# A change to a kernel

A Trainium2 kernel in Tile. Each change is traced through the code before it is run; then its result is given, and at the end why.

## The inputs

From the reference program:

~~~python
kernel_name = 'mk_gnn_resnorm_d4_gnn_r16_a76f2f'
~~~

The reference program's inputs, by name, type and shape:

~~~text
x: float32 [6250, 256]
src: int32 [100000]
dst: int32 [100000]
edge_attr_128: float32 [100000, 128]
edge_weight: float32 [100000]
L0_gnn_W: float32 [256, 256]
L0_gnn_b: float32 [256]
L1_gnn_W1: float32 [256, 256]
L1_gnn_b1: float32 [256]
L1_gnn_W2: float32 [256, 256]
L1_gnn_b2: float32 [256]
L1_gnn_eps: float32 []
L1_gnn_gamma: float32 [256]
L1_gnn_beta: float32 [256]
L2_gnn_eps: float32 [1]
L2_gnn_W1: float32 [256, 256]
L2_gnn_b1: float32 [256]
L2_gnn_g1: float32 [256]
L2_gnn_be1: float32 [256]
L2_gnn_W2: float32 [256, 256]
L2_gnn_b2: float32 [256]
L2_gnn_g2: float32 [256]
L2_gnn_be2: float32 [256]
L3_gnn_w_W: float32 [256, 256]
L3_gnn_w_b: float32 [256]
L3_gnn_ew_W: float32 [128, 256]
L3_gnn_ew_b: float32 [256]
L3_gnn_a_W: float32 [768, 1]
L3_gnn_a_b: float32 [1]
~~~

## The kernel

This version passes the check below. Parts that the changes do not touch are left out, as marked.

~~~python
import math
import concourse.bass as bass
import concourse.tile as tile
from concourse import mybir
from concourse.masks import make_identity
FT = mybir.dt.float32
I32 = mybir.dt.int32
AF = mybir.ActivationFunctionType
OP = mybir.AluOpType
AX = mybir.AxisListType
DVE = mybir.EngineType.DVE
PSUM = bass.MemoryType.PSUM
DRAM = bass.MemoryType.DRAM
P = 128
N = 6250
D = 256
DK = D // P
E = 100000
DE = 128
NB = -(-N // P)
EC = E // P
ET = E - P * EC
NCOL = EC + 1
REG = 16
T = -(-((E + 127 * NB) // P) // REG) * REG
TCH = -(-T // P)
GRP = 4
LN_EPS = 1e-5
SLOPE = 0.2
NEG = -1e30
IN_RANGE = "block numbers are clamped to 0..NB-1 on the chip"
F32R = mybir.dt.float32r
BF16 = mybir.dt.bfloat16
F16 = mybir.dt.float16
I16 = mybir.dt.int16
GT = -(-E // (P * P))
GF = E // (P * P)
STRETCHES = [(0, NCOL, 0, 17)]
# ... lines 39 to 45 stand in the diff
def _windows(rows):
    p = rows / N
    out = []
    for c0, c1, t0, n in STRETCHES:
        lo, hi = [], []
        for d in range(NB + 1):
            e = E * _below(d)
            past = min(max(e - c0 * P, 0.0), (c1 - c0) * P)
            sd = (past * p * (1 - p) + p * p * e * (1 - _below(d))) ** 0.5
            at = p * min(max(e - c0 * P, -1e9), 1e9)
            lo.append(0 if d == 0 else at - SURE * sd)
            hi.append(0 if d == 0 else at + SURE * sd)
        for t in range(n):
            ds = [d for d in range(NB) if lo[d] <= 128 * t + 127 and hi[d + 1] > 128 * t]
            out.append((ds[0], ds[-1] + 1) if ds else (NB - 1, NB))
    return out
def _d_tiles(b):
    p = _below(b + 1) - _below(b)
    return math.ceil((E * p + SURE * (E * p * (1 - p)) ** 0.5) / P)
WINDOWS = [_windows(min(P, N - b * P)) for b in range(NB)]
W_MAX = max(hi - lo for w in WINDOWS for lo, hi in w)
FIRST = 20
NA = NB - FIRST
D_TILES = [0] * H1 + [_d_tiles(b) for b in range(H1, NB)]
D_FIRST = [sum(D_TILES[:b]) for b in range(NB)]
D_ROOM = [E] * H1 + [P * t for t in D_TILES[H1:]]
TD = sum(D_TILES)
D_PAD = P * max(D_TILES)
W0 = 2 * D
W3 = D + 2
AWAY = -1e38
CHUNK = 6
PLACED = 192
NONE = N // 2
def _placed(c):
    p, q = (N - (NB - 1) * P) / N, P / N
    lo = p * c * P - 4 * (p * c * P) ** 0.5
    hi = q * (c + 1) * P + 4 * (q * (c + 1) * P) ** 0.5
    return max(0, math.floor(lo / P)), math.floor(hi / P) + 1
IN = [_placed(c) for c in range(PLACED)]
T_PLACED = max(hi for lo, hi in IN)
class Ctx:
    pass
def rows_of(b):
    return min(P, N - b * P)
def make_consts(k):
    nc, c = k.nc, k.const
    k.ident = c.tile([P, P], FT, name="ident")
    make_identity(nc, k.ident)
    k.iota_row = c.tile([P, P], FT, name="iota_row")
    nc.gpsimd.iota(k.iota_row, pattern=[[1, P]], base=0, channel_multiplier=0,
                   allow_small_or_imprecise_dtypes=True)
    k.iota_p = c.tile([P, 1], FT, name="iota_p")
    nc.gpsimd.iota(k.iota_p, pattern=[[0, 1]], base=0, channel_multiplier=1,
                   allow_small_or_imprecise_dtypes=True)
    k.eps = c.tile([P, 1], FT, name="eps")
    nc.vector.memset(k.eps, LN_EPS)
def bcast_row(k, pool, vec, n, name):
    t = pool.tile([P, n], FT, name=name)
    k.nc.sync.dma_start(t, bass.AP(tensor=vec.tensor, offset=vec.offset, ap=[[0, P], [1, n]]))
    return t
def column(k, pool, vec, n, name):
    t = pool.tile([P, n], FT, name=name)
    with k.nc.allow_non_contiguous_dma(reason="a bias vector"):
        k.nc.sync.dma_start(t, bass.AP(tensor=vec.tensor, offset=vec.offset, ap=[[1, P], [P, n]]))
    return t
def weight(k, pool, w, rows, cols, name):
    t = pool.tile([P, rows // P, cols], FT, name=name)
    k.nc.sync.dma_start(t, w.rearrange("(c p) m -> p c m", p=P))
    return t
# ... lines 116 to 132 left out
    before = k.psum.tile([P, NB], FT, name="ps_a")
    nc.tensor.matmul(before, k.upper, cnt, start=True, stop=True)
# ... lines 135 to 188 left out
def edge_scores(k, pool, attr, ew_w, ew_b, a_w, out):
    nc = k.nc
    w = weight(k, pool, ew_w, DE, D, "ew_w")
# ... lines 192 to 194 left out
    def chunk(at, n_e, cols, dst):
# ... lines 196 to 219 left out
        nc.scalar.copy(dst, pt[:n_e, :cols])
# ... lines 221 to 223 left out
        at = pool.tile([P, step, DE], FT, name="at", bufs=3)
        nc.sync.dma_start(at[:, :n, :], full[:, c0:c0 + n, :])
        chunk(at, P, n, out[:, c0:c0 + n])
    at = pool.tile([P, step, DE], FT, name="at", bufs=3)
    nc.sync.dma_start(at[:ET, 0, :], attr[P * EC:E, :])
    chunk(at, ET, 1, out[:ET, EC:NCOL])
def blocks_of(k, bt_row, t0):
    _, v = k.nc.values_load_multi_w_load_instructions(
# ... lines 232 to 234 left out
def aggregate(k, table, width, idx, loc, scale, bt_row, prepare=None):
    nc = k.nc
    nc.vector.memset(k.acc, 0.0)
    with k.tc.tile_pool(name="gather", bufs=1) as pool:
        for t0 in range(0, T, REG):
            blk = blocks_of(k, bt_row, t0)
            if prepare is not None:
                prepare(t0, blk)
            for t in range(t0, t0 + REG):
# ... lines 244 to 248 left out
                if scale is None:
# ... lines 250 to 255 left out
                a = k.acc[:, bass.ds(blk[t - t0], 1), :width]
# ... lines 257 to 267 left out
def transposed(k, dst, src):
    pt = k.psum.tile([P, DK, P], FT, name="ps_a")
    for j in range(DK):
        k.nc.tensor.transpose(pt[:, j, :], src[:, j * P:(j + 1) * P], k.ident)
    k.nc.scalar.copy(dst, pt)
# ... lines 273 to 286 left out
def groups():
    for b0 in range(0, NB, GRP):
        yield b0, min(GRP, NB - b0)
def linear_table(k, pool, w, b, table):
    nc = k.nc
    w_raw = weight(k, pool, w, D, D, "w_raw")
    w_t = pool.tile([P, DK, D], FT, name="w_t")
    for o in range(DK):
        transposed(k, w_t[:, :, o * P:(o + 1) * P], w_raw[:, o, :])
# ... lines 296 to 304 left out
def finish_l0(k, pool, table):
    for b in range(NB):
        y = pool.tile([P, D], FT, name="y0", bufs=3)
        k.nc.vector.tensor_add(y, k.x[:, b, :], k.acc[:, b, :D])
        layernorm(k, pool, k.x[:, b, :], y)
        store_block(k, table, b, k.x[:, b, :])
def finish_l1(k, pool, a, table):
    nc = k.nc
    w1 = weight(k, pool, a["L1_gnn_W1"], D, D, "w1")
    w2 = weight(k, pool, a["L1_gnn_W2"], D, D, "w2")
# ... lines 315 to 319 left out
    for b0, n in groups():
        z_t = pool.tile([P, DK, GRP * P], FT, name="z_t", bufs=2)
        for i in range(n):
            z = pool.tile([P, D], FT, name="z1", bufs=3)
            nc.vector.scalar_tensor_tensor(z, k.x[:, b0 + i, :], eps1, k.acc[:, b0 + i, :D],
                                           op0=OP.mult, op1=OP.add)
            transposed(k, z_t[:, :, i * P:(i + 1) * P], z)
        y_t = pool.tile([P, DK, GRP * P], FT, name="y_t", bufs=2)
        for o in range(DK):
            py = k.psum.tile([P, GRP * P], FT, name="ps_b")
            times_t(k, py[:, :n * P], w1, z_t[:, :, :n * P], o)
# ... lines 331 to 357 left out
def finish_l2(k, pool, a):
    nc = k.nc
    w1 = weight(k, pool, a["L2_gnn_W1"], D, D, "w1")
    w2 = weight(k, pool, a["L2_gnn_W2"], D, D, "w2")
# ... lines 362 to 367 left out
    def linear(c, b0, n, w, rhs_t, bias, stats):
        valid = min(N, (b0 + n) * P) - b0 * P
        for o in range(DK):
            py = k.psum.tile([P, GRP * P], FT, name="ps_b")
# ... lines 372 to 375 left out
    def normed(b0, n, scale, shift):
        y_t = pool.tile([P, DK, GRP * P], FT, name="y_t", bufs=2)
# ... lines 378 to 381 left out
    for c, (b0, n) in enumerate(groups()):
        h_t = pool.tile([P, DK, GRP * P], FT, name="z_t", bufs=2)
        for i in range(n):
            h = pool.tile([P, D], FT, name="z1", bufs=3)
            nc.vector.scalar_tensor_tensor(h, k.x[:, b0 + i, :], eps1, k.acc[:, b0 + i, :D],
# ... lines 387 to 390 left out
    for c, (b0, n) in enumerate(groups()):
        linear(c, b0, n, w2, normed(b0, n, scale, shift), b2, st[1])
    scale, shift = batchnorm(k, pool, st[1], g2, be2, "2")
    for b0, n in groups():
# ... lines 395 to 403 left out
def rows_everywhere(k, dst, src):
    for b0, n in groups():
        pb = k.psum.tile([P, GRP * P], FT, name="ps_a")
# ... lines 407 to 409 left out
        k.nc.scalar.copy(dst[:, b0 * P:(b0 + n) * P], pb[:, :n * P])
def attention_nodes(k, pool, a, table, sj_table, si):
    nc = k.nc
    w = weight(k, pool, a["L3_gnn_w_W"], D, D, "w1")
# ... lines 414 to 423 left out
        z = pool.tile([P, D], FT, name="z1", bufs=3)
# ... lines 425 to 474 left out
def finish_l3(k, pool, out):
    nc = k.nc
    for b in range(NB):
        x = k.x[:, b, :]
        rs = pool.tile([P, 1], FT, name="rs", bufs=3)
        nc.vector.tensor_scalar(rs, k.acc[:, b, D:], 1e-30, None, op0=OP.max)
        nc.vector.reciprocal(rs, rs)
        o = pool.tile([P, D], FT, name="o3", bufs=3)
        nc.vector.tensor_scalar(o, k.acc[:, b, :D], rs, None, op0=OP.mult)
# ... lines 484 to 495 left out
    at = shift + GF * P * P
# ... lines 497 to 499 left out
def to_columns(k, psum, dst, src):
    for g0 in range(0, GT, 4):
# ... lines 502 to 506 left out
        k.nc.scalar.copy(dst[:, g0 * P:g0 * P + w], pt[:, :w])
class Slots:
# ... lines 509 to 518 left out
        self.before = pool.tile([P, P], F16, name="before")
        nc.vector.tensor_scalar(self.before, k.iota_row, k.iota_p, None, op0=OP.is_gt)
# ... lines 521 to 541 left out
    def counts(self, oh):
        nc, rows = self.k.nc, self.ROWS
        self.cnt = [self.psum.tile([P, 512], FT, name="ps_rk", bufs=3) for _ in range(2)]
# ... lines 545 to 570 left out
        nc.tensor.matmul(rk, self.before, oh, start=True, stop=False)
# ... lines 572 to 587 left out
class Scores:
    STEP = 12
    def __init__(self, k, pool, psum, attr, ew_w, ew_b, a_w, out, ready):
# ... lines 591 to 596 left out
        with k.tc.tile_pool(name="score_in", bufs=1) as tmp:
# ... lines 598 to 624 left out
        self.at, self.a_t = {}, {}
# ... lines 626 to 628 left out
        at = self.at[c] = self.pool.tile([P, self.STEP, DE], FT, name="at", bufs=2)
# ... lines 630 to 635 left out
    def turn(self, pool, i):
        c0, n, n_e = self.units[i]
        at, off = (self.at[EC], 0) if c0 == EC else (self.at[c0 // self.STEP * self.STEP], c0 % self.STEP)
# ... lines 639 to 643 left out
        self.k.nc.scalar.copy(a_t[:, :w_all], pa[:, :w_all])
# ... lines 645 to 676 left out
class Placed:
    def __init__(self, k, pool, psum, slots, rec, out):
# ... lines 679 to 681 left out
        self.at = pool.tile([P, PLACED], FT, name="place")
# ... lines 683 to 693 left out
        self.acc, self.rhs = {}, {}
    def halves(self, f, c0, c1):
        x, hi, lo = self.rec[:, c0:c1, f], self.v[:, c0:c1, f], self.v[:, c0:c1, f + 2]
        self.k.nc.scalar.copy(hi, x)
# ... lines 698 to 707 left out
        slot = []
# ... lines 709 to 714 left out
    def use(self, c0):
        nc = self.k.nc
        rhs, slot = self.rhs.pop(c0)
        for j in range(4):
            lo, hi = IN[c0 + j]
            for t in range(lo, hi):
                cols = [c for c, (l, h) in enumerate(IN) if l <= t < h]
                if c0 + j == cols[0]:
                    self.acc[t] = self.psum.tile([P, NB, 6], FT, name="ps_rk", bufs=3)
                nc.tensor.matmul(self.acc[t].rearrange("p b f -> p (b f)"), slot[j][:, (t - lo) * P:(t - lo + 1) * P],
                                 rhs[:, j, :, :].rearrange("p b f -> p (b f)"), start=(c0 + j == cols[0]),
                                 stop=(c0 + j == cols[-1]))
                if c0 + j == cols[-1]:
                    acc = self.acc.pop(t)
                    nc.scalar.copy(self.out[:, :, t, :], acc[:, :, 0:4])
                    nc.vector.tensor_add(self.out[:, :, t, 2:], self.out[:, :, t, 2:], acc[:, :, 4:6])
# ... lines 731 to 745 left out
def halves(k, hi, lo, x):
    k.nc.scalar.copy(hi.bitcast(F32R), x)
    k.nc.vector.tensor_sub(lo.bitcast(F32R), x, hi)
def load_block(k, pool, table, b, name="xb", bufs=3):
    t = pool.tile([P, D], FT, name=name, bufs=bufs)
    n = rows_of(b)
    if n < P:
        k.nc.vector.memset(t, 0.0)
    k.nc.sync.dma_start(t[:n, :], table[b * P:b * P + n, :])
    return t
# ... lines 756 to 777 left out
def most_pairs(d0, d1):
# ... lines 779 to 785 left out
    every = [count(d) for d in range(0, H1, 4)]
    return max(n for n, _ in every), max(n for _, n in every)
class Pairs:
    def __init__(self, k, pool, b, d0, d1, loc, rel):
        self.b, self.d0, self.d1 = b, d0, d1
        self.tiles = [t for t in range(S_TILES) if WINDOWS[b][t][0] < d1 and WINDOWS[b][t][1] > d0]
# ... lines 792 to 800 left out
        self.at, o = {}, 0
# ... lines 802 to 827 left out
        self.at, o = [], 0
# ... lines 829 to 833 left out
        assert all(self.of(d) for d in blocks)
# ... lines 835 to 837 left out
def by_source(k, pool, psum, hot, h, table, width, idx, loc, rel, load, finish, scale=None):
    nc = k.nc
    near = [Near(b, h) for b in range(NB)]
    units = [(b, q) for b in range(NB) for q in range(len(near[b].quads))]
    nn, nf = max(v.n for v in near), S_TILES - min(v.n for v in near)
    pairs = max(v.pairs for v in near)
    exact = scale is not None
    sides, far, sums, later = {}, {}, {}, []
    def open_block(b):
        v, s = near[b], b * S_TILES
# ... lines 848 to 873 left out
    def build(i):
        b, q = units[i]
        v = near[b]
# ... lines 877 to 884 left out
            steps = [(t, x) for t in v.of(d) for x in by_s]
            for m, (t, x) in enumerate(steps):
                o = (v.at[t] + d) * P
                nc.tensor.matmul(pa[:, j * P:(j + 1) * P], od[:, o:o + P], x[:, t, :], start=(m == 0),
                                 stop=(m == len(steps) - 1))
        a = pool.tile([P, 4, P], FT if exact else F32R, name="a_hi", bufs=4)
        nc.scalar.copy(a[:, :n, :].rearrange("p j s -> p (j s)"), pa[:, :n * P])
        return a
    def product(ps, a, row, start, stop):
        if exact:
            nc.tensor.matmul(ps, a, row, start=start, stop=stop)
        else:
            sum_halves(k, ps, a, row, start, stop)
    def use(i, a):
        b, q = units[i]
        v = near[b]
        if q == 0:
            sums[b] = psum.tile([P, D], FT, name="ps_g", bufs=2)
        ps, m, n_q = sums[b], S_TILES - v.n, len(v.quads)
        if later:
            later.pop(0)()
        for j in range(q * m // n_q, (q + 1) * m // n_q):
            g = pool.tile([P, width], FT, name="g", bufs=16 if exact else 8)
            col = b * S_TILES + v.n + j
            gather(k, g, table, idx[:, col:col + 1])
            product(ps, far[b][j], g, j == 0, False)
        ds = v.quads[q]
        for j, d in enumerate(ds):
            product(ps, a[:, j, :], hot(d), False, q == n_q - 1 and j == len(ds) - 1)
        if q == n_q - 1:
            later.extend(finish(b, ps))
            del sides[b], far[b], sums[b]
    with k.tc.manual_schedule():
        open_block(0)
        stages(len(units), 2, build, use)
        for f in later:
            f()
def direct_l0(k, pool, psum, a, hot, table, idx, loc, rel, keep, out_rows, out_x):
    nc = k.nc
    made = {}
    more = pool.tile([P, H0 - FIRST, W0], FT, name="more_rows")
    nc.sync.dma_start(more, table[FIRST * P:H0 * P, :].rearrange("(b p) d -> p b d", p=P))
    def load(b):
        made[b, "x"] = load_block(k, pool, a["x"], b)
    def finish(b, ps):
        y = made[b, "y"] = pool.tile([P, D], FT, name="y0", bufs=3)
        def add():
            nc.vector.tensor_add(y, made.pop((b, "x")), ps)
            made[b, "ln"] = spread(k, pool, y)
        def norm():
            normalized(k, y, y, *made.pop((b, "ln")))
            t = keep[:, b, :] if b < NA else pool.tile([P, W0], FT, name="hl", bufs=2)
            halves(k, t[:, :D], t[:, D:], y)
            store_block(k, out_rows, b, t, W0)
            store_block(k, out_x, b, y)
        return [add, norm]
    by_source(k, pool, psum, lambda d: hot[:, d, :] if d < FIRST else more[:, d - FIRST, :], H0, table, W0, idx, loc, rel, load, finish)
def direct_l1(k, pool, psum, a, rows_at, table, idx_d, loc_d, loc, rel, x_in, out_x):
    nc = k.nc
    w1 = weight(k, pool, a["L1_gnn_W1"], D, D, "w1")
    w2 = weight(k, pool, a["L1_gnn_W2"], D, D, "w2")
    b1 = column(k, pool, a["L1_gnn_b1"], DK, "b1")
    b2 = bcast_row(k, pool, a["L1_gnn_b2"], D, "b2")
    gamma = bcast_row(k, pool, a["L1_gnn_gamma"], D, "gamma")
    beta = bcast_row(k, pool, a["L1_gnn_beta"], D, "beta")
    eps1 = one_plus(k, pool, a["L1_gnn_eps"], "eps1")
    scaled = pool.tile([P, P], FT, name="scaled")
    nc.vector.tensor_scalar(scaled, k.ident, eps1, None, op0=OP.mult)
    later = []
# ... lines 954 to 964 stand in the diff
            for o in range(DK):
                py = psum.tile([P, GRP * P], FT, name="ps_b", bufs=2)
                times_t(k, py[:, :n * P], w1, self.z_t[:, :, :n * P], o)
                nc.scalar.activation(self.y_t[:, o, :n * P], py[:, :n * P], AF.Relu, bias=b1[:, o:o + 1])
        def second(self, i):
            self.pr[i] = psum.tile([P, GRP * P], FT, name="ps_b", bufs=2)[:, :D]
            times(k, self.pr[i], self.y_t[:, :, i * P:(i + 1) * P], w2)
        def sums(self, i):
            r = self.r[i] = pool.tile([P, D], FT, name="r1", bufs=3)
            nc.vector.tensor_add(r, b2, self.pr.pop(i))
            nc.vector.tensor_add(r, r, self.x[i])
            self.ln[i] = spread(k, pool, r)
        def middle(self, i):
            r, (mv, rs) = self.r[i], self.ln[i]
            nc.vector.reciprocal(rs, rs)
            nc.vector.scalar_tensor_tensor(r, r, mv[:, 0:1], gamma, op0=OP.subtract, op1=OP.mult)
            nc.vector.scalar_tensor_tensor(r, r, rs, beta, op0=OP.mult, op1=OP.add)
            nc.vector.scalar_tensor_tensor(r, r, 0.0, self.x.pop(i), op0=OP.max, op1=OP.add)
            self.ln[i] = spread(k, pool, r)
        def end(self, i):
            mv, rs = self.ln.pop(i)
            nc.vector.reciprocal(rs, rs)
            less = pool.tile([P, 1], FT, name="less1", bufs=3)
            nc.vector.tensor_scalar(less, mv[:, 0:1], rs, -1.0, op0=OP.mult, op1=OP.mult)
            y = pool.tile([P, D], FT, name="y1", bufs=2)
            nc.scalar.activation(y, self.r.pop(i), AF.Identity, bias=less, scale=rs)
            store_block(k, out_x, self.b0 + i, y)
        def pieces(self):
            def piece(m):
                for f, lag in ((self.second, 0), (self.end, 3), (self.middle, 2), (self.sums, 1)):
                    if 0 <= m - lag < self.n:
                        f(m - lag)
            return [self.first] + [lambda m=m: piece(m) for m in range(self.n + 3)]
    def after(*fs):
        later.extend(fs)
    chunks = [(b, c0, min(CHUNK, D_TILES[b] - c0)) for b in range(H1, NB) for c0 in range(0, D_TILES[b], CHUNK)]
    opened, far_group, far_sum = {}, {}, {}
    def open_chunk(c):
        b, c0, m = chunks[c]
        at = D_FIRST[b] + c0
        if c0 == 0:
            i = (b - H1) % GRP
            if i == 0:
                far_group[b] = Group(b, min(GRP, NB - b))
            far_group[b - i].load(i)
        s = pool.tile([P, CHUNK, P], F32R, name="cs", bufs=2)
        one_hots(k, s[:, :m, :], loc_d[:, at:at + m])
        rows = []
        for j in range(m):
            rows.append(pool.tile([P, W0], FT, name="g", bufs=11))
            gather(k, rows[-1], table, idx_d[:, at + j:at + j + 1])
        opened[c] = s, rows
    def use_chunk(c):
        b, c0, m = chunks[c]
        s, rows = opened.pop(c)
        if c0 == 0:
            far_sum[b] = psum.tile([P, D], FT, name="ps_g", bufs=1)
        ps = far_sum[b]
        for j in range(m):
            sum_halves(k, ps, s[:, j, :], rows[j], start=(c0 + j == 0), stop=(c0 + j == D_TILES[b] - 1))
        if c0 + m == D_TILES[b]:
            i = (b - H1) % GRP
            g = far_group[b - i]
            z = pool.tile([P, D], FT, name="z1", bufs=2)
            nc.vector.scalar_tensor_tensor(z, g.x[i], eps1, far_sum.pop(b), op0=OP.mult, op1=OP.add)
            after(lambda: g.turn(i, z))
            if i == g.n - 1:
                after(*g.pieces())
        if c + 1 < len(chunks):
            open_chunk(c + 1)
    steps = [(d0, b) for d0 in range(0, H1, 4) for b in range(NB)]
    ones, sums, near_group, made = {}, {}, {}, {}
    def open_step(i):
        d0, b = steps[i]
        ones[i] = Pairs(k, pool, b, d0, d0 + 4, loc, rel)
    def build(i):
        d0, b = steps[i]
        p = ones.pop(i)
        pa = psum.tile([P, 4 * P], FT, name="ps_q", bufs=2)
        for m, t in enumerate(p.tiles):
            lo, hi = p.spans[t]
            new = next((d for d in range(lo, hi) if p.of(d)[0] == t), hi)
            for d, e in ((lo, new), (new, hi)):
                if d < e:
                    nc.tensor.matmul(pa[:, (d - d0) * P:(e - d0) * P], p.by_source(t), p.by_target(t, d, e - d),
                                     start=(m == 0), stop=(m == len(p.tiles) - 1 and e == hi))
        at = made[i] = pool.tile([P, 4 * P], F32R, name="a_hi", bufs=3)
        nc.scalar.copy(at, pa)
    def use(i):
        d0, b = steps[i]
        at, n = made.pop(i), rows_of(b)
        if b == 0:
            sums[0] = psum.tile([P, DK, 4 * P], FT, name="ps_acc", bufs=1)
        acc = sums[0]
        for o in range(DK):
            for part in range(2):
                row = rows_at(b)[:n, part * D + o * P:part * D + (o + 1) * P]
# ... lines 1062 to 1079 stand in the diff
        open_chunk(0)
        done = 0
        for i in range(len(steps) + 1):
            if i + 1 < len(steps):
# ... lines 1084 to 1090 stand in the diff
                use(i - 1)
            want = min(len(chunks), (i + 1) * len(chunks) // (len(steps) - 10))
            while done < want:
                use_chunk(done)
                done += 1
        while later:
            later.pop(0)()
def direct_l2(k, pool, a, hot, idx, loc, rel, scale, x_in, out_rows, out_x, si):
    nc = k.nc
    w1 = weight(k, pool, a["L2_gnn_W1"], D, D, "w1")
    w2 = weight(k, pool, a["L2_gnn_W2"], D, D, "w2")
    b1, g1, be1, b2, g2, be2 = (column(k, pool, a[f"L2_gnn_{n}"], DK, f"c_{n}")
                                for n in ("b1", "g1", "be1", "b2", "g2", "be2"))
    eps1 = one_plus(k, pool, a["L2_gnn_eps"], "eps1")
    big = pool.tile([P, DK, NB * P], FT, name="big")
    n_chunks = len(list(groups()))
    st = [pool.tile([P, DK, n_chunks, nc.vector.BN_STATS_DIM], FT, name=f"st{i}") for i in (1, 2)]
    def linear(c, b0, n, w, rhs_t, bias, stats):
        valid = min(N, (b0 + n) * P) - b0 * P
        for o in range(DK):
            py = k.psum.tile([P, GRP * P], FT, name="ps_b")
            times_t(k, py[:, :n * P], w, rhs_t[:, :, :n * P], o)
            z = big[:, o, b0 * P:(b0 + n) * P]
            nc.scalar.activation(z, py[:, :n * P], AF.Identity, bias=bias[:, o:o + 1])
            nc.vector.bn_stats(stats[:, o, c, :], z[:, :valid])
    def normed(pool, b0, n, scale, shift):
        y_t = pool.tile([P, DK, GRP * P], FT, name="y_t", bufs=2)
        for o in range(DK):
            nc.scalar.activation(y_t[:, o, :n * P], big[:, o, b0 * P:(b0 + n) * P], AF.Relu,
                                 bias=shift[:, o:o + 1], scale=scale[:, o:o + 1])
        return y_t
    with (
        k.tc.tile_pool(name="d2s", bufs=1) as s2,
        k.tc.tile_pool(name="d2s_ps", bufs=2, space=PSUM) as psum,
    ):
        k.psum = psum
        h_t, x_of = {}, {}
        def load(b):
            x_of[b] = load_block(k, s2, x_in, b)
        def finish(b, ps):
            c, i = divmod(b, GRP)
            n = min(GRP, NB - c * GRP)
            z = s2.tile([P, D], FT, name="z1", bufs=2)
            def add():
                nc.vector.scalar_tensor_tensor(z, x_of.pop(b), eps1, ps, op0=OP.mult, op1=OP.add)
            def turn():
                if i == 0:
                    h_t[c] = s2.tile([P, DK, GRP * P], FT, name="z_t", bufs=2)
                transposed(k, h_t[c][:, :, i * P:(i + 1) * P], z)
            def first():
                linear(c, c * GRP, n, w1, h_t.pop(c), b1, st[0])
            return [add, turn] + [first] * (i == n - 1)
        by_source(k, s2, psum, lambda d: hot[:, d, :], H2, x_in, D, idx, loc, rel, load, finish, scale)
    with (
        k.tc.tile_pool(name="d2t", bufs=1) as pool2,
        k.tc.tile_pool(name="d2t_ps", bufs=2, space=PSUM) as psum,
    ):
        k.psum = psum
        rows = AttentionRows(k, pool2, psum, a, out_rows, out_x, si)
        group = list(groups())
        y_t, made = {}, {}
        with k.tc.manual_schedule():
            s, shift = batchnorm(k, pool, st[0], g1, be1, "1")
            y_t[0] = normed(pool2, *group[0], s, shift)
            for c, (b0, n) in enumerate(group):
                if c + 1 < len(group):
                    y_t[c + 1] = normed(pool2, *group[c + 1], s, shift)
                linear(c, b0, n, w2, y_t.pop(c), b2, st[1])
            s, shift = batchnorm(k, pool, st[1], g2, be2, "2")
            def load(b):
                made[b, "x"] = load_block(k, pool2, x_in, b, bufs=4)
            def norm(b):
                c, i = divmod(b, GRP)
                if i == 0:
                    y_t[c] = normed(pool2, *group[c], s, shift)
            def add(b):
                c, i = divmod(b, GRP)
# ... lines 1168 to 1188 left out
class AttentionRows:
    def __init__(self, k, pool, psum, a, table, out_x, si):
        self.k, self.pool, self.psum, self.table, self.si = k, pool, psum, table, si
        self.w = weight(k, pool, a["L3_gnn_w_W"], D, D, "w3")
# ... lines 1193 to 1197 left out
    def turn(self, b, x):
# ... lines 1199 to 1202 left out
        self.k.nc.scalar.copy(self.x_t[b], pt)
# ... lines 1204 to 1221 left out
def node_rows(k, pool, psum, loc, rows):
    nc = k.nc
    for t0 in range(0, TS, P):
# ... lines 1225 to 1228 left out
        nc.scalar.copy(r[:n, :], pt[:n, :])
        nc.sync.dma_start(rows[t0:t0 + n, :], r[:n, :])
def direct_l3(k, pool, psum, table, out, idx, loc, rel, te, si, node_row, x_in, also):
    nc = k.nc
    n = S_TILES
    near = [near_tiles(b, H3) for b in range(NB)]
    nn, nf = max(near), n - min(near)
    pairs = max(sum(hi - lo for lo, hi in WINDOWS[b][:near[b]]) for b in range(NB))
    made = {}
    hot = pool.tile([P, H3, W3], FT, name="hot3")
    for d in range(H3):
# ... lines 1240 to 1242 left out
    sj = pool.tile([P, H3 * P], FT, name="sj_row")
    for d0 in range(0, H3, 4):
        w = min(4, H3 - d0)
# ... lines 1246 to 1248 left out
        nc.scalar.copy(sj[:, d0 * P:(d0 + w) * P], pe[:, :w * P])
    def rows(b):
        g = made[b, "g"] = pool.tile([P, nf, W3], FT, name="g3", bufs=4)
        for j in range(near[b], n):
            gather(k, g[:, j - near[b], :], table, idx[:, b * n + j:b * n + j + 1])
# ... lines 1254 to 1266 left out
    def near_scores(b):
# ... lines 1268 to 1270 left out
        for t in range(near[b]):
# ... lines 1272 to 1279 left out
    def scores(b):
        ep, m = made[b, "ep"], near[b]
# ... lines 1282 to 1291 left out
    def largest(b):
        off = made.pop((b, "off"))
        m = None
        for t0 in range(0, n, 4):
# ... lines 1296 to 1298 left out
            nc.vector.tensor_tensor_reduce(far[:, :w * P], made[b, "pe"].pop(t0)[:, :w * P],
                                           off[:, t0 * P:(t0 + w) * P], 1.0, AWAY if last is None else last, OP.add,
# ... lines 1301 to 1317 left out
    def weights(b):
        m = near[b]
# ... lines 1320 to 1337 left out
    def matrices(b):
        od, osw = made.pop((b, "od")), made.pop((b, "osw"))
        w, o, at = WINDOWS[b], 0, []
        for t in range(near[b]):
            at.append(o - w[t][0])
            o += w[t][1] - w[t][0]
        mats = made[b, "mats"] = pool.tile([P, H3, P], FT, name="mats", bufs=2)
        made[b, "blocks"] = [d for d in range(H3) if any(w[t][0] <= d < w[t][1] for t in range(near[b]))]
        for d0 in range(0, len(made[b, "blocks"]), 4):
            ds = made[b, "blocks"][d0:d0 + 4]
            pa = psum.tile([P, 4 * P], FT, name="ps_q", bufs=2)
            for j, d in enumerate(ds):
                steps = [(t, i) for t in range(near[b]) if w[t][0] <= d < w[t][1] for i in range(3)]
# ... lines 1351 to 1355 left out
            nc.scalar.copy(mats[:, ds[0]:ds[0] + len(ds), :].rearrange("p j s -> p (j s)"), pa[:, :len(ds) * P])
    def sums(b):
        g, s, mats = made.pop((b, "g")), made.pop((b, "s")), made.pop((b, "mats"))
        ps = made[b, "sum"] = psum.tile([P, D + 1], FT, name="ps_g", bufs=2)
        for j in range(n - near[b]):
# ... lines 1361 to 1364 left out
    def nodes(b):
        made[b, "x"] = load_block(k, pool, x_in, b)
# ... lines 1367 to 1398 left out
def read_lists(k, rec, placed, base, idx, loc, rel):
    nc = k.nc
    with k.tc.tile_pool(name="lists_in", bufs=1) as pool:
        for b0, b1 in ((0, 4), (4, NB - 1), (NB - 1, NB)):
# ... lines 1403 to 1419 left out
    for i, (b0, b1) in enumerate(((0, NB - 1), (NB - 1, NB))):
# ... lines 1421 to 1437 left out
def direct(k, a, out, dram, lists, bad):
# ... lines 1439 to 1460 left out
    with tc.tile_pool(name="rows", bufs=1) as rows:
        first = rows.tile([P, FIRST, W0], FT, name="first_rows")
        with tc.tile_pool(name="placed", bufs=1) as pool:
# ... lines 1464 to 1466 left out
        with (
            tc.tile_pool(name="node_rows", bufs=1) as pool,
            tc.tile_pool(name="node_rows_ps", bufs=2, space=PSUM) as psum,
        ):
            node_rows(k, pool, psum, loc_s, node_row)
        with tc.tile_pool(name="kept", bufs=1) as kept:
            keep = kept.tile([P, NA, W0], FT, name="keep")
            with (
                tc.tile_pool(name="d0", bufs=1) as pool,
                tc.tile_pool(name="d0_ps", bufs=2, space=PSUM) as psum,
# ... lines 1477 to 1481 left out
            with (
                tc.tile_pool(name="d1", bufs=1) as pool,
                tc.tile_pool(name="d1_ps", bufs=1, space=PSUM) as psum,
# ... lines 1485 to 1488 left out
    with tc.tile_pool(name="d2", bufs=1) as pool:
        hot = pool.tile([P, H2, D], FT, name="hot2")
        nc.sync.dma_start(hot, xs[2][0:H2 * P, :].rearrange("(b p) d -> p b d", p=P))
        w = pool.tile([P, TS], FT, name="w")
        w8 = [pool.tile([P, TS], BF16, name=f"w8_{i}") for i in range(3)]
        with tc.tile_pool(name="weights_in", bufs=1) as tmp:
            r = read_records(k, tmp, rec)
            nc.vector.tensor_copy(te, r[:, :, 3])
            nc.scalar.copy(w, r[:, :, 2])
            rest = tmp.tile([P, TS], FT, name="rest")
            nc.scalar.copy(w8[0], r[:, :, 2])
            nc.vector.tensor_sub(rest, r[:, :, 2], w8[0])
            nc.scalar.copy(w8[1], rest)
            nc.vector.tensor_sub(w8[2], rest, w8[1])
        direct_l2(k, pool, a, hot, idx_s, loc_s, rel, (w, w8), xs[2], rows3, xs[3], si)
    with (
        tc.tile_pool(name="d3", bufs=1) as pool,
        tc.tile_pool(name="d3_ps", bufs=2, space=PSUM) as psum,
# ... lines 1507 to 1509 left out
def general(k, a, out, dram):
    nc, tc = k.nc, k.tc
    with tc.tile_pool(name="edges", bufs=1) as edges:
# ... lines 1513 to 1526 left out
        with tc.tile_pool(name="sort", bufs=1) as sort:
# ... lines 1528 to 1549 left out
            scatter(k, r_d, addr_d, rec_d, "scatter_d")
            with tc.tile_pool(name="lin", bufs=1) as lin:
                linear_table(k, lin, a["L0_gnn_W"], a["L0_gnn_b"], tab[0])
            addr_s = sort.tile([P, NCOL], I32, name="addr_s")
            place(k, sort, key_s, addr_s, bt_s)
            r_s = sort.tile([P, NCOL, 4], FT, name="r_s")
            nc.vector.tensor_copy(r_s[:, :, 0], key_d)
            nc.vector.tensor_single_scalar(lo, key_s, P - 1, op=OP.bitwise_and)
            nc.vector.tensor_copy(r_s[:, :, 1], lo)
            nc.vector.tensor_copy(r_s[:, :, 2], wt)
            with tc.tile_pool(name="score", bufs=1) as score:
                edge_scores(k, score, a["edge_attr_128"], a["L3_gnn_ew_W"], a["L3_gnn_ew_b"],
                            a["L3_gnn_a_W"], r_s[:, :, 3])
            scatter(k, r_s, addr_s, rec_s, "scatter_s")
        with tc.tile_pool(name="sorted", bufs=1) as pool:
            for rec, n, cols in ((rec_s, 4, (idx_s, loc_s, w_s, t_s)), (rec_d, 2, (idx_d, loc_d))):
                r = pool.tile([P, T, n], FT, name=f"sorted{n}")
                nc.sync.dma_start(r.rearrange("p t f -> p (t f)"),
                                  rec.rearrange("(p t) f -> p (t f)", p=P))
                for i, c in enumerate(cols):
                    nc.vector.tensor_copy(c, r[:, :, i])
        with tc.tile_pool(name="acc", bufs=1) as acc:
            k.acc = acc.tile([P, NB, D + 1], FT, name="acc")
            aggregate(k, tab[0], D, idx_s, loc_s, None, bt_s)
            with tc.tile_pool(name="l0", bufs=1) as pool:
                finish_l0(k, pool, tab[1])
            aggregate(k, tab[1], D, idx_d, loc_d, None, bt_d)
            with tc.tile_pool(name="l1", bufs=1) as pool:
                finish_l1(k, pool, a, tab[2])
            aggregate(k, tab[2], D, idx_s, loc_s, w_s, bt_s)
            with tc.tile_pool(name="l2", bufs=1) as pool:
                finish_l2(k, pool, a)
            with tc.tile_pool(name="l3", bufs=1) as l3:
                si = l3.tile([P, NB], FT, name="si")
                segmax = l3.tile([P, NB], FT, name="segmax")
                e = l3.tile([P, T], FT, name="e")
                rows = l3.tile([P, NB * P], FT, name="rows")
                with tc.tile_pool(name="l3n", bufs=1) as pool:
                    attention_nodes(k, pool, a, tab[3], sj_table, si)
                rows_everywhere(k, rows, si)
                with tc.tile_pool(name="l3s", bufs=1) as pool:
                    attention_scores(k, pool, sj_table, idx_s, loc_s, t_s, rows, bt_s, e, segmax)
                max_rows = l3.tile([P, NB * P], FT, name="max_rows")
                rows_everywhere(k, max_rows, segmax)
                me = l3.tile([P, T], FT, name="me")
                def weights(t0, blk):
                    s = slice(t0, t0 + REG)
                    for t in range(t0, t0 + REG):
                        lookup(k, l3, me, t, loc_s, max_rows, blk[t - t0])
                    nc.vector.tensor_sub(e[:, s], e[:, s], me[:, s])
                    nc.scalar.activation(e[:, s], e[:, s], AF.Exp)
                aggregate(k, tab[3], D + 1, idx_s, loc_s, e, bt_s, prepare=weights)
                finish_l3(k, l3, out)
def prepare(k, a, table0, first, rec, placed, ends, idx_d, loc_d, bad):
    nc, tc = k.nc, k.tc
    far = (NB + 1) * P
    flat = lambda t: t.rearrange("p g c -> p (g c)")
    with (
        tc.tile_pool(name="prep", bufs=1) as prep,
        tc.tile_pool(name="prep_ps", bufs=2, space=PSUM) as ps,
    ):
        k.psum = ps
        addr = prep.tile([P, NCOL], I32, name="addr")
        r_s = prep.tile([P, NCOL, 4], FT, name="r_s")
        over = prep.tile([NB, 1], FT, name="over")
        sb = prep.tile([P, NCOL], F16, name="sb")
        slots = Slots(k, prep, ps, sb, addr, over)
        src = load_columns(k, prep, a["src"], I32, "src_c", far)
        dst = load_columns(k, prep, a["dst"], I32, "dst_c", far)
# ... lines 1619 to 1625 stand in the diff
                nc.gpsimd.memset(none[:, :, i], v)
            f1, f2 = (cols.tile([P, GT, P], FT, name=f"f{i}") for i in range(2))
            with tc.tile_pool(name="blocks", bufs=1) as blocks:
                tmp = blocks.tile([P, GT, P], I32, name="tmp")
                nc.vector.tensor_single_scalar(flat(tmp), flat(src), 7, op=OP.arith_shift_right)
                nc.vector.tensor_copy(flat(f1), flat(tmp))
            to_columns(k, ps, sb, f1)
            wt = load_columns(k, cols, a["edge_weight"], FT, "wt_c", 0.0)
            to = rec.rearrange("(p t) f -> p (t f)", p=P)[:, :TS * 4].rearrange("p (r f) -> p r f", r=49)
            nc.sync.dma_start(to, none.rearrange("p t f -> p (t f)").unsqueeze(1).to_broadcast([P, 49, TS // 49 * 4]))
            nc.vector.tensor_single_scalar(flat(src), flat(src), P - 1, op=OP.bitwise_and)
            nc.vector.tensor_copy(flat(f2), flat(src))
            nc.vector.tensor_copy(flat(f1), flat(dst))
            for c in scores.order[:2]:
                scores.load(c)
            with tc.tile_pool(name="ranks", bufs=1) as ranks:
                oh = ranks.tile([P, NB, NCOL], F16, name="oh")
                slots.counts(oh)
                to_columns(k, ps, r_s[:, :, 1], f2)
                to_columns(k, ps, r_s[:, :, 0], f1)
                to_columns(k, ps, r_s[:, :, 2], wt)
                slots.bases()
                lo, hi = slots.PARTS[0]
                for b in range(NB):
                    slots.rank(0, b, oh[:, b, lo:hi])
                slots.rows(0)
        with tc.tile_pool(name="score", bufs=1) as pool:
            nxt = load_columns(k, pool, a["dst"], I32, "nxt_c", far, shift=1)
            extra = {}
            def at(i, f, *v):
                extra.setdefault(i, []).append(lambda: f(*v))
            def rank(b):
                lo, hi = slots.PARTS[1]
                t = pool.tile([P, NCOL], F16, name="oh1", bufs=3)[:, :hi - lo]
                slots.hot(t, b, lo, hi)
                slots.rank(1, b, t)
            for b in range(NB):
                at(b // 3 + 2, rank, b)
# ... lines 1664 to 1669 stand in the diff
            def turn_weight(o):
                transposed(k, w_t[:, :, o * P:(o + 1) * P], w_raw[:, o, :])
            def turn(b):
                x_ts[b] = pool.tile([P, DK, P], FT, name="x_t", bufs=2)
                transposed(k, x_ts[b], load_block(k, pool, a["x"], b))
            def row(b):
                ph = ps.tile([P, D + 1], FT, name="ps_b", bufs=3)[:, :D]
                times(k, ph, x_ts.pop(b), w_t)
                h = pool.tile([P, D], FT, name="h", bufs=2)
                nc.vector.tensor_add(h, bias, ph)
                t = first[:, b, :] if b < FIRST else pool.tile([P, W0], FT, name="hl", bufs=2)
                halves(k, t[:, :D], t[:, D:], h)
                store_block(k, table0, b, t, W0)
            for o in range(DK):
                at(30 + o, turn_weight, o)
            for b in range(NB):
                at(33 + 3 * b, turn, b)
                at(35 + 3 * b, row, b)
            for vec, col, v in ((a["src"], ends[0], 0), (a["dst"], ends[1], 2 * far)):
                nc.sync.dma_start(col[:E], vec)
                t = pool.tile([P, D_PAD // P], I32, name=f"behind{v}")
                nc.gpsimd.memset(t, v)
                nc.sync.dma_start(col[E:].rearrange("(p t) -> p t", p=P), t)
            cnt = pool.tile([P, NB + 1], FT, name="cnt")
            db = pool.tile([P, GT * P], FT, name="db")
            late = pool.tile([P, GT * P], FT, name="late")
            ones = pool.tile([P, P], FT, name="ones_pp")
            def blocks():
                nc.vector.memset(ones, 1.0)
                for i, f in ((dst, db), (nxt, late)):
                    nc.vector.tensor_single_scalar(flat(i), flat(i), 7, op=OP.arith_shift_right)
                    nc.vector.tensor_copy(f, flat(i))
                nc.vector.tensor_tensor(late, late, db, op=OP.is_lt)
                nc.vector.tensor_reduce(cnt[:, NB:], late, AX.X, OP.add)
            def count(b):
                t = pool.tile([P, GT * P], FT, name="oh2", bufs=1)
                nc.vector.tensor_scalar(t, db, float(b), None, op0=OP.is_equal, op1=OP.add,
                                        accum_out=cnt[:, b:b + 1])
            def limits():
                total = ps.tile([1, NB + 1], FT, name="ps_a")
                nc.tensor.matmul(total, ones[:, :1], cnt, start=True, stop=True)
                n_d = pool.tile([1, NB + 1], FT, name="n_d")
                nc.vector.tensor_copy(n_d, total)
                end = pool.tile([1, NB], FT, name="end")
                nc.vector.tensor_tensor_scan(end, ones[:1, :NB], n_d[:, :NB], 0.0, op0=OP.mult, op1=OP.add)
                starts = pool.tile([1, NB], I32, name="starts")
                nc.vector.tensor_sub(starts, end, n_d[:, :NB])
                room = pool.tile([1, NB], FT, name="room")
                for b in range(NB):
                    nc.vector.memset(room[:, b:b + 1], float(D_ROOM[b]))
                wrong = pool.tile([1, NB + 2], FT, name="wrong")
                nc.vector.tensor_tensor(wrong[:, :NB], n_d[:, :NB], room, op=OP.is_gt)
                nc.vector.tensor_copy(wrong[:, NB:NB + 1], n_d[:, NB:])
                n_over = ps.tile([1, 1], FT, name="ps_a")
                nc.tensor.matmul(n_over, ones[:NB, :1], over, start=True, stop=True)
                nc.vector.tensor_copy(wrong[:, NB + 1:], n_over)
                nc.vector.tensor_reduce(bad, wrong, AX.X, OP.add)
                return starts
            to = pool.tile([P, TD], I32, name="dst_d")
            begin = {}
            def addresses(starts, b0):
                n = min(REG, NB - b0)
                _, v = nc.values_load_multi_w_load_instructions(
                    starts[0:1, b0:b0 + n], engines=[mybir.EngineType.SP], min_val=0, max_val=E,
                    skip_runtime_bounds_check_because="counts of edges")
                begin.update(zip(range(b0, b0 + n), v))
            def edges(b, col, into):
                t = slice(D_FIRST[b], D_FIRST[b] + D_TILES[b])
                nc.sync.dma_start(into[:, t], col[bass.ds(begin[b], P * D_TILES[b])].rearrange("(p t) -> p t", p=P))
            def local():
                for b in range(H1, NB):
# ... lines 1741 to 1745 left out
            for b in range(H1, NB):
                if (b - H1) % REG == 0:
                    at(i0 + 2 + 3 * (b - H1), lambda b=b: addresses(got[0], b))
                at(i0 + 3 + 3 * (b - H1), edges, b, ends[0], idx_d)
                at(i0 + 4 + 3 * (b - H1), edges, b, ends[1], to)
            at(i0 + 6 + 3 * (NB - H1), local)
# ... lines 1752 to 1756 left out
def gnn(tc, a, out):
# ... lines 1758 to 1760 left out
    with (
        tc.tile_pool(name="const", bufs=1) as const,
        tc.tile_pool(name="dram", bufs=1, space=DRAM) as dram,
    ):
# ... lines 1765 to 1767 left out
        with tc.tile_pool(name="lists", bufs=1) as lists:
# ... lines 1769 to 1771 left out
        _, (v,) = nc.values_load_multi_w_load_instructions(
            flag, min_val=0, max_val=1, skip_runtime_bounds_check_because="0 or 1")
        with tc.If(v == 1):
            with tc.tile_pool(name="psum_g", bufs=2, space=PSUM) as psum:
                k.psum = psum
                general(k, a, out, dram)
_INS = [
    "x", "src", "dst", "edge_attr_128", "edge_weight", "L0_gnn_W", "L0_gnn_b", "L1_gnn_W1", "L1_gnn_b1",
# ... lines 1780 to 1783 left out
def kernel(**inputs):
# ... lines 1785 to 1789 left out
    for name in _INS:
        v = np.asarray(inputs[name])
# ... lines 1792 to 1800 left out
~~~

## The check

Each version is built for the chip and then run in the instruction-level simulator with its race detector on. The run must end, and the outputs must be finite and agree with the reference within bounds. A version can fail by a data race, a semaphore race, a deadlock, NaN or inf, wrong values, a read of memory that it has not written, or a refusal by the build. The simulator fills memory that was never written with NaN and refuses most reads of bytes that still belong to an earlier tile. Tile gives a tile its slot at its first write; tiles of one tag take their slots in the order in which the code first writes them, while other ready work may be reordered; a deadlock over slots is found when the kernel is built.

## Change 1, to the kernel above

~~~diff
--- before.py
+++ after.py
@@ -39,7 +39,7 @@
 S_TILES = sum(n for _, _, _, n in STRETCHES)
 TS = NB * S_TILES
 S_ROWS = -(-(S_TILES * P * NB + E) // P)
-H0, H1, H2, H3 = 24, 16, 9, 3
+H0, H1, H2, H3 = 24, 12, 9, 3
 SURE = 3.5
 def _below(d):
     return min(1.0, d * P / N) ** 0.5
@@ -954,11 +954,16 @@
     class Group:
         def __init__(self, b0, n):
             self.b0, self.n, self.x, self.r, self.ln, self.pr = b0, n, {}, {}, {}, {}
-            self.z_t = pool.tile([P, DK, GRP * P], FT, name="z_t", bufs=2)
+            self.z_t = None
+        def inputs(self):
+            if self.z_t is None:
+                self.z_t = pool.tile([P, DK, GRP * P], FT, name="z_t", bufs=2)
+            return self.z_t
         def load(self, i):
-            self.x[i] = load_block(k, pool, x_in, self.b0 + i, name="x1", bufs=12)
+            near = self.b0 < H1
+            self.x[i] = load_block(k, pool, x_in, self.b0 + i, name="xn" if near else "x1", bufs=4 if near else 8)
         def turn(self, i, z):
-            transposed(k, self.z_t[:, :, i * P:(i + 1) * P], z)
+            transposed(k, self.inputs()[:, :, i * P:(i + 1) * P], z)
         def first(self):
             n = self.n
             self.y_t = pool.tile([P, DK, GRP * P], FT, name="y_t", bufs=2)
@@ -1062,18 +1067,18 @@
                 nc.tensor.matmul(acc[:, o, :], row.bitcast(F32R), at[:n, :], start=(b == 0 and part == 0),
                                  stop=(b == NB - 1 and part == 1))
         g = near_group.get(d0)
-        if b == 8:
+        if b == 18:
             g = near_group[d0] = Group(d0, 4)
             for j in range(4):
                 g.load(j)
-        if 16 <= b < 20:
-            j = b - 16
+        if 26 <= b < 30:
+            j = b - 26
             for o in range(DK):
                 nc.tensor.matmul(acc[:, o, j * P:(j + 1) * P], g.x[j][:, o * P:(o + 1) * P], scaled, start=False,
                                  stop=False)
         if b == NB - 1:
             for o in range(DK):
-                nc.scalar.copy(g.z_t[:, o, :], acc[:, o, :])
+                nc.scalar.copy(g.inputs()[:, o, :], acc[:, o, :])
             after(*g.pieces())
     with k.tc.manual_schedule():
         open_step(0)
@@ -1084,7 +1089,7 @@
                 open_step(i + 1)
             if i < len(steps):
                 build(i)
-            for _ in range(2 if len(later) > 9 else 1):
+            for _ in range(1 + len(later) // 5):
                 if later:
                     later.pop(0)()
             if i:
@@ -1619,7 +1624,6 @@
         scatter = Scatter(k, r_s, addr, rec, "scatter")
         scores = Scores(k, prep, ps, a["edge_attr_128"], a["L3_gnn_ew_W"], a["L3_gnn_ew_b"], a["L3_gnn_a_W"],
                         r_s[:, :, 3], scatter.columns)
-        w_raw = weight(k, prep, a["L0_gnn_W"], D, D, "w_raw")
         with tc.tile_pool(name="cols", bufs=1) as cols:
             none = cols.tile([P, TS // 49, 4], FT, name="none")
             for i, v in enumerate((float(NONE), -1.0, 0.0, 0.0)):
@@ -1664,6 +1668,7 @@
             at(NB // 3 + 3, slots.rows, 1)
             at(NB // 3 + 4, slots.too_many)
             at(NB // 3 + 4, lambda: setattr(scores, "placed", Placed(k, pool, ps, slots, r_s, placed)))
+            w_raw = weight(k, pool, a["L0_gnn_W"], D, D, "w_raw")
             w_t = pool.tile([P, DK, D], FT, name="w_t")
             bias = bcast_row(k, pool, a["L0_gnn_b"], D, "b_row")
             x_ts = {}
~~~

### Trace

1. The diff, hunk by hunk.
 - `H1` goes 16 → 12. Touched: `D_TILES`, `D_FIRST`, `D_ROOM`, `TD`, `D_PAD`, far blocks 12..48, `steps`, `chunks`.
 - `Group` makes its `z_t` lazily in `inputs()`. Its blocks of x go to tag `xn` (4 slots, near) or `x1` (8 slots, far), where `x1` had 12.
 - The near group is created and loaded at b = 18 instead of 8, and its `scaled` matmuls run at b = 26..29. The final copies write `g.inputs()`.
 - The pops from `later` become `1 + len(later) // 5`.
 - `w_raw` moves from pool `prep` to pool `score`.

2. Tile counts. `_below(d)` is sqrt(0.02048 d). Block 12: p = 0.02024, (2024 + 156)/128 = 17.03, so 18 tiles. Blocks 13, 14, 15 give 17, 16, 16. Block 25: 1547.8/128 = 12.09, so 13. Block 26: 1519.7/128 = 11.87, so 12. Block 48: 8. With `CHUNK = 6`, blocks 12..25 have 3 chunks each (42) and blocks 26..48 have 2 each (46): 88 chunks. `steps` has 3 · 49 = 147 entries. Does every far block still fall into a group? 37 blocks make nine groups of 4 and one of 1 (block 48), which `min(GRP, NB - b)` gives. Near groups have b0 0, 4, 8, all below 12, so `self.b0 < H1` separates the tags properly.

3. Edge lists. `D_PAD` becomes 128 · 18 = 2304. `edges` reads `P * D_TILES[b]` from a start of at most E, ending at most at E + 2304, and `col[E:]` is filled by a tile of `D_PAD // P` = 18 columns; both follow the constant. `addresses` now runs at b = 12, 28, 44 with n = 16, 16, 5. The last use of the first batch, `edges(27, ends[1])`, is at i0 + 49, and the next load is at i0 + 50, so each block's start is known before its use. The value of `i0` and the loop that consumes `extra` are left out. More edges than the room sets `bad`, and `general` takes over.

4. `w_raw`. It is 2 · 256 · 4 = 2 KiB. Its only printed reader here is `turn_weight` at unit 30 and later, after the `weight` DMA at the head of the same pool. Its bytes may come from the closed `cols` pool; the pool's tracked dependencies order the DMA behind their readers. `prep` shrinks by the same 2 KiB during `cols`, and in `score` the sum is neutral. TD grows by 18+17+16+16 = 67 columns, 268 bytes for each such tile. The full totals cannot be formed from the printed lines.

5. Near accumulation. `g.x[j]` is read at b = 26..29, loaded at b = 18. Accumulation bits: `start` is only at b = 0, part 0, over the full 512 columns for each `o`, so the bits are set long before b = 26. The `scaled` matmuls use `start=False`, and the chain's `stop` comes at b = 48. The Trainium skill's PSUM page says a matmul without `first_mm` adds where the bit is set, so the term is added once.

6. Can a slot be wanted before the popped closure that frees it? Under `manual_schedule` the code order counts, so `later` has to be run by hand. With s = i + 1, chunk count C is reached at s = ceil(1.5568 C). Pops come before `use` and before `use_chunk`. Near groups push 8 entries at s = 50, 99, 148. A far block pushes 1, and a finished group of 4 pushes 9.

7. Around s = 50. C = 24 (s = 38) is drained well before 50. C = 30 is pushed at 47 and popped at 48. At 50 there are 8 entries; 51 → 6; 52 → 4 plus C = 33 → 5; 53 → 3; 56 → 0. C = 36 pushes 9 at 57, then 7, 5, 3, and 61 → 2 plus one. All turns are popped well before the second following z.

8. Around s = 99, the crowded place. Tag `z1` has two slots, so the z of one block needs the turn of the block two earlier. C = 62 ends group 32..35 at s = 97: 9 entries. 98 → 7. 99 → 5, then near +8 → 13. 100 pops 3 → 10, plus C = 64 → 11. 101 pops 3 → 8. 102 pops 2 → 6. 103 pops 2 → 4, plus C = 66 → 5. 104 pops 2 → 3. 105 pops 1 → 2, namely the turns of C = 64 and C = 66. 106 pops the turn of C = 64, and only then does `use_chunk` in that iteration write the z of C = 68. The reader precedes the writer by one position: `later.pop(0)()` stands above `while done < want`. Closed, with no slack.

9. `z_t`, two slots. At s = 99 the group 32..35 has had its turn and its `first` popped at 98, so the near copy finds a slot. The next far group's first turn is at 106, and the near `first` (sixth in the queue at 99) went at 101 at the latest. At s = 50 the group 20..23 holds one slot, group 16..19 is finished, and the near copy takes the other. At s = 148 every far entry is gone: 9 at 134, 7, 5, then 3 + 6 = 9 at 137, and these drain. Lazy creation also makes the call order match the write order.

10. `xn`, four slots. Loads are at s = 20, 69, 118. The first group's pieces end by 56 and the second's by 105. The last `middle` pops x before the next load, so it holds. `x1`, eight slots: block n needs the `middle` of n − 8. Block 40 opens at s = 109; group 32..35's `middle(0)` is its fifth entry, popped at 100. The later ones follow likewise. `n == 1` for block 48 loads one x only. The total of 4 + 8 slots equals the former 12.

11. End of the run. C = 78 (s = 122) gives 9, 7, 5, then 125 → 3 + 1, 126 → 3, 127 → 2, 128 → 1 + 1, 130 → 0. C = 84 at 131 pops at 132. C = 86 gives 9 at 134, and C = 88's z needs C = 84's turn, already popped. `y_t` and `r1` keep their order within the FIFO. PSUM tags in d1 are unchanged.

12. Weighing. No printed fault is certain. The riskiest access is the z write for C = 68 at s = 106, closed by `later.pop(0)()` preceding `use_chunk(done)`. The remaining doubt lies in the unprinted `i0` bound and in space totals growing by some hundreds of bytes. The forecast is a pass.

Verdict before the run: it passes the check (chance of passing: 80 in 100).

### Result

The version passed the check. It also gave the right result on a Trainium2 chip.

## Why change 1 passed

A near version deadlocked:

~~~text
DeadlockException: Deadlock detected!
Tile z1_27201 (needed by I-27202, InstTensorScalarPtr from kernel.py::1029) is waiting for a slot of tag 'z1' (without tag= or offset=, a tile's tag is its name) of pool 'd1' (bufs=2); all of that tag's slots are held by z1_26800, z1_27038.
Tile g_27416 (needed by I-27419, InstDMACopy from kernel.py::773) is waiting for a slot of tag 'g' (without tag= or offset=, a tile's tag is its name) of pool 'd1' (bufs=11); all of that tag's slots are held by g_27207, g_27211, g_27215, g_27219, g_27223, g_27227, g_27346, g_27350, g_27354, g_27358, g_27412.
[cut]
~~~

From that version to this one:

~~~diff
--- before.py
+++ after.py
@@ -955,9 +955,14 @@
         def __init__(self, b0, n):
             self.b0, self.n, self.x, self.r, self.ln, self.pr = b0, n, {}, {}, {}, {}
-            self.z_t = pool.tile([P, DK, GRP * P], FT, name="z_t", bufs=2)
+            self.z_t = None
+        def inputs(self):
+            if self.z_t is None:
+                self.z_t = pool.tile([P, DK, GRP * P], FT, name="z_t", bufs=2)
+            return self.z_t
         def load(self, i):
-            self.x[i] = load_block(k, pool, x_in, self.b0 + i, name="x1", bufs=12)
+            near = self.b0 < H1
+            self.x[i] = load_block(k, pool, x_in, self.b0 + i, name="xn" if near else "x1", bufs=4 if near else 8)
         def turn(self, i, z):
-            transposed(k, self.z_t[:, :, i * P:(i + 1) * P], z)
+            transposed(k, self.inputs()[:, :, i * P:(i + 1) * P], z)
         def first(self):
             n = self.n
@@ -1063,10 +1068,10 @@
                                  stop=(b == NB - 1 and part == 1))
         g = near_group.get(d0)
-        if b == 8:
+        if b == 18:
             g = near_group[d0] = Group(d0, 4)
             for j in range(4):
                 g.load(j)
-        if 16 <= b < 20:
-            j = b - 16
+        if 26 <= b < 30:
+            j = b - 26
             for o in range(DK):
                 nc.tensor.matmul(acc[:, o, j * P:(j + 1) * P], g.x[j][:, o * P:(o + 1) * P], scaled, start=False,
@@ -1074,5 +1079,5 @@
         if b == NB - 1:
             for o in range(DK):
-                nc.scalar.copy(g.z_t[:, o, :], acc[:, o, :])
+                nc.scalar.copy(g.inputs()[:, o, :], acc[:, o, :])
             after(*g.pieces())
     with k.tc.manual_schedule():
@@ -1085,5 +1090,5 @@
             if i < len(steps):
                 build(i)
-            for _ in range(2 if len(later) > 9 else 1):
+            for _ in range(1 + len(later) // 5):
                 if later:
                     later.pop(0)()
~~~

The narrowest place is tag `z1`, with two slots. Each z is read by a `turn` queued in `later`, so a z write waits for the turn of two blocks earlier. The need for that turn comes from the code (`bufs=2`, `manual_schedule`) and from the message.

With `H1` 12, a two-chunk block ends about every 3.1 iterations. The last turn of a group of four and the eight entries of `after(*g.pieces())` put nine entries ahead of the next turn.

Under the near version's `range(2 if len(later) > 9 else 1)`, a hand count (not run) gives:
- nine entries queued at s = 72;
- block 28's turn pushed at 75 behind six, popped at 82;
- block 30's z written at 81, one iteration before that pop.

The message shows a stall on this tag: `z1_27201` waits while `z1_26800` and `z1_27038` hold both slots. That these are blocks 38, 36 and 37 is likely; the message names no blocks. The full `g` tag is likely a consequence.

With `range(1 + len(later) // 5)` the same turn goes at 79. The worst place is s = 106, after a near group's eight entries at 99. There `later.pop(0)()` pops the turn of C = 64 before `use_chunk(done)` writes the z of C = 68.

The first kernel has the old line too. Its 76 chunks over 186 iterations put such blocks about 4.9 apart, which protected it.

The trace in hindsight. The forecast was right. Step 8 decided it: its queue counts from s = 97 to 106 all recount, including 13 at 99 and the turn of C = 64 popped at 106 just before the z of C = 68. Steps 7 and 11 skip s = 72 to 96; under the new line those iterations have slack (turn at 79, z at 81). Steps 3, 4 and 12 left `i0` and the space totals open because lines are left out. The passing result shows that the space fits and that the schedule of `edges` and `addresses` works for the tested input; the chip run gives the right result too.

To carry over. When a change speeds up the producers of a small-slot tag whose reader sits in a deferred queue, run the queue by hand after each bulk push, and check that the reader of the tile `bufs` places earlier is popped before the next write.
